# A change to a kernel

A Trainium2 kernel in raw Bass. Each change is traced through the code before it is run; then its result is given, and at the end why.

## The inputs

From the reference program:

~~~python
kernel_name = 'mk_gnn_resnorm_d1_gnn_r8_99b27d'
_drawn_inputs = setup_inputs
def setup_inputs(seed: int=0):
    np.random.seed(seed)
    _w = jnp.asarray
    def _rec_inputs():
        import jax
        import jax.numpy as jnp
        _gk = jax.random.key(seed)
        x = -0.0003713 + 1 * jax.random.normal(jax.random.fold_in(_gk, 1), (6250, 128), jnp.float32)
        _s = jax.random.randint(jax.random.fold_in(_gk, 2), (100000,), 0, 6250, jnp.int32)
        _d = jax.random.randint(jax.random.fold_in(_gk, 3), (100000,), 0, 6250, jnp.int32)
        _loop = jnp.arange(6250, dtype=jnp.int32)
        src = jnp.concatenate([_s, _d, _loop])
        dst = jnp.concatenate([_d, _s, _loop])
        _o = jnp.argsort(dst, stable=True)
        src = src[_o]
        dst = dst[_o]
        edge_attr_128 = 5.93493e-05 + 1.00006 * jax.random.normal(jax.random.fold_in(_gk, 11), (206250, 128), jnp.float32)
        return (x, src, dst, edge_attr_128)
    x, src, dst, edge_attr_128 = _rec_inputs()
    def _L0_gnn_setup():
        import jax, jax.numpy as jnp
        import numpy as np
        N_NODES = 12500
        N_EDGES = 75000
        HIDDEN = 128
        key = jax.random.key(seed)
        ks = jax.random.split(key, 12)
        s = 0.05
        x = jax.random.normal(ks[0], (N_NODES, HIDDEN), dtype=jnp.float32)
        edge_index = jax.random.randint(ks[1], (2, N_EDGES), 0, N_NODES, dtype=jnp.int64)
        edge_features = jax.random.normal(ks[2], (N_EDGES, HIDDEN), dtype=jnp.float32)
        global_feat = jax.random.normal(ks[3], (1, HIDDEN), dtype=jnp.float32)
        W_c = jax.random.normal(ks[4], (3 * HIDDEN, HIDDEN), dtype=jnp.float32) * s
        b_c = jnp.zeros((HIDDEN,), dtype=jnp.float32)
        W1 = jax.random.normal(ks[5], (HIDDEN, HIDDEN), dtype=jnp.float32) * s
        b1 = jnp.zeros((HIDDEN,), dtype=jnp.float32)
        W2 = jax.random.normal(ks[6], (HIDDEN, HIDDEN), dtype=jnp.float32) * s
        b2 = jnp.zeros((HIDDEN,), dtype=jnp.float32)
        W3 = jax.random.normal(ks[7], (HIDDEN, HIDDEN), dtype=jnp.float32) * s
        b3 = jnp.zeros((HIDDEN,), dtype=jnp.float32)
        return {'x': x, 'edge_index': edge_index, 'edge_features': edge_features, 'global_feat': global_feat, 'W_c': W_c, 'b_c': b_c, 'W1': W1, 'b1': b1, 'W2': W2, 'b2': b2, 'W3': W3, 'b3': b3}
    _L0_gnn_all = _L0_gnn_setup()
    _L0_gnn_in = {k: v for k, v in _L0_gnn_all.items() if k in ('global_feat', 'W_c', 'b_c', 'W1', 'b1', 'W2', 'b2', 'W3', 'b3')}
    del _L0_gnn_all
    return {'x': x, 'src': src, 'dst': dst, 'edge_attr_128': edge_attr_128, 'L0_gnn_global_feat': _L0_gnn_in['global_feat'], 'L0_gnn_W_c': _L0_gnn_in['W_c'], 'L0_gnn_b_c': _L0_gnn_in['b_c'], 'L0_gnn_W1': _L0_gnn_in['W1'], 'L0_gnn_b1': _L0_gnn_in['b1'], 'L0_gnn_W2': _L0_gnn_in['W2'], 'L0_gnn_b2': _L0_gnn_in['b2'], 'L0_gnn_W3': _L0_gnn_in['W3'], 'L0_gnn_b3': _L0_gnn_in['b3']}
def setup_inputs(seed=0):
    import zlib
    import numpy as np
    out = dict(_drawn_inputs(seed))
    spreads = {'L0_gnn_b_c': (0.0, 0.8),
     'L0_gnn_b1': (0.0, 0.8),
     'L0_gnn_b2': (0.0, 0.303),
     'L0_gnn_b3': (0.0, 0.1)}
    factors = {}
    for name, (base, spread) in spreads.items():
        noise = np.random.default_rng([zlib.crc32(name.encode()), seed]).standard_normal(out[name].shape)
        drawn = base * np.exp(spread * noise) if base else spread * noise
        out[name] = jnp.asarray(drawn.astype(out[name].dtype))
    for name, factor in factors.items():
        out[name] = (out[name] * factor).astype(out[name].dtype)
    return out
~~~

## The kernel

This version passes the check below. Parts that the changes do not touch are left out, as marked.

~~~python
import concourse.bass as bass
from concourse import mybir
from contextlib import ExitStack
def gnn_bucketed_edge_sum_mlp_layernorm(nc, x, xT, src, feats, glob, W_c, b_c, W1, b1, W2, b2, W3, b3, out):
    fp32, f16, i32 = mybir.dt.float32, mybir.dt.float16, mybir.dt.int32
    ALU = mybir.AluOpType
    ACT = mybir.ActivationFunctionType
    AX = mybir.AxisListType
    P = 128
    N, D = x.shape
    E = src.shape[0]
    TP = 128
    COLS = E // TP
    REST = E - COLS * TP
    TILES = COLS + 1
    ROWS = 3
    TPB = 2
    NBAT = TILES // TPB
    SLOTS = 120
    K = -(-N // P)
    KS = K + 1
    ROWF = D + 1
    BLK = ROWS * ROWF
    CB = 4
    XS = 4
    BODY = CB * XS
# ... lines 27 to 33 stand in the diff
    TURNS = JB // STREAMS
    HALF = JB // 2
    GAP = ROWS
# ... lines 37 to 43 stand in the diff
    TSHIFT = 9
    assert TROWS == 1 << TSHIFT
    STEPS = -(-((E + K * (STREAMS * GAP + TROWS - 1)) // TROWS) // MS) * MS
    SURE = -(-(E + K * STREAMS * GAP) // TROWS)
    MOST = (E + K * (STREAMS * GAP + TROWS - 1)) // TROWS
    SPARE = 512
    SPT = 12
    SPARES = -(-(MOST - SURE) // SPT)
# ... lines 52 to 54 left out
    ENDS = -(-KS // AT_ONCE)
    FILLS = SPARES + ENDS
    END_GAP = GAP - 1 + PIECE
    assert FILLS <= BODIES and PIECES % 32 == 0
    FAR = (SPT * SPARES + 1) * TROWS
    JUNK = (MOST + 2) * TROWS + FAR + STREAMS * SPARE
    DROWS = JUNK + P * PIECE
    UNIT = 3
    RUNITS = ROWF // UNIT
# ... lines 64 to 71 left out
    buckets = nc.dram_tensor("buckets", (DROWS, ROWF), fp32, kind="Internal").ap()
    units = buckets.rearrange("r (u w) -> (r u) w", w=UNIT)
# ... lines 74 to 76 left out
    with ctx:
        def sb(name, shape, dt=fp32):
            return ctx.enter_context(nc.sbuf_tensor(name, shape, dt))
        def sem(name):
            return ctx.enter_context(nc.semaphore(name))
# ... lines 82 to 88 left out
        block_no = sb("block_no", [P, P], f16)
# ... lines 90 to 102 left out
        arena_words = max(2 * TILES + TILES // 2 + XS * CB * TPB * ROWF + 4 * TPB * ROWS * SLOTS + STREAMS * BLK + 5 * JB + STEPS,
# ... lines 104 to 110 left out
        ids_i = carve(TILES, i32)
        local1 = carve(TILES)
        key16 = carve(TILES // 2, f16)
        feat = carve(XS * CB * TPB * ROWF).rearrange("p (s t f) -> p s t f", s=XS, f=ROWF)
        perm = carve(4 * TPB * ROWS * SLOTS).rearrange("p (s t n) -> p s t n", s=4, t=TPB)
        rows = carve(STREAMS * BLK).rearrange("p (s n) -> p s n", s=STREAMS)
        border = carve(JB)
        count_f = carve(JB)
        incl_f = carve(JB)
        tmp_f = carve(JB)
        whole16 = carve(JB // 2, f16)
        pair16 = carve(HALF // 2, f16)
# ... lines 123 to 133 stand in the diff
        small = sb("small", [P, 12])
        small_i = sb("small_i", [P, 2], i32)
        small16 = sb("small16", [P, 1], f16)
        gap_at = sb("gap_at", [P, STREAMS], i32)
# ... lines 138 to 140 left out
        fill_at = sb("fill_at", [P, FILLS])
        fill_now = sb("fill_now", [P, 1], i32)
        window = sb("window", [1, STEPS], i32)
        slot_f = sb("slot_f", [P, 2, CB * TPB])
        picked = sb("picked", [P, CB * TPB, K])
        reach = sb("reach", [P, RS, P], f16)
        index = sb("index", [P, XS, CB], i32)
# ... lines 148 to 191 left out
        ps = ctx.enter_context(nc.psum_tensor("ps", [P, 8, 512], fp32))
        CNT, BOFF, RISE, SMALL, PAIRS, WINDOW = 0, 2, 0, 6, 7, 3
        MOVED, RANK, GOTO = 0, 4, 6
# ... lines 195 to 225 left out
        places_made = sem("places_made")
# ... lines 227 to 242 left out
        feats_loaded = [sem(f"feats_loaded{s}") for s in range(XS)]
# ... lines 244 to 251 left out
        rows_ready = sem("rows_ready")
        reach_made = sem("reach_made")
        reach_used = sem("reach_used")
        index_ready = sem("index_ready")
# ... lines 256 to 262 stand in the diff
        apart_made = sem("apart_made")
        last_marked = sem("last_marked")
        summed = sem("summed")
        evicted = sem("evicted")
# ... lines 267 to 304 left out
        exp_done = [sem(f"exp{n}_done") for n in (1, 2)]
        log_done = [sem(f"log{n}_done") for n in (1, 2)]
        hidden = [sem(f"hidden{n}_ready") for n in (1, 2)]
        def wait(eng, s, value):
# ... lines 309 to 317 stand in the diff
            return min(CB, NBAT - c * CB)
        block = ctx.enter_context(nc.Block())
        @block.sync
        def _(sp):
            sp.dma_start(ids_i[0:TP, 0:COLS], src_v).then_inc(ids_loaded, 16)
            sp.wait_ge(pads_set, 1)
            sp.dma_start(ids_i[0:REST, COLS:TILES], src[COLS * TP:E].rearrange("(p t) -> p t", t=1))\
              .then_inc(ids_loaded, 16)
            def load(c, s):
                n = CB * TPB * ROWF
                sp.dma_start(feat[0:TP, s, :, :].rearrange("p t f -> p (t f)"), feats_v[:, bass.ds(c * n, n)])\
                  .then_inc(feats_loaded[s], 16)
            for s in range(XS):
                load(s, s)
            sp.wait_ge(zeros_set, 1)
# ... lines 333 to 340 stand in the diff
            for s in range(XS):
                reload(1, s)
            with sp.Fori(2, BODIES) as i:
# ... lines 344 to 349 stand in the diff
            s, n = c % XS, (NBAT - c * CB) * TPB - 1
            sp.dma_start(feat[0:REST, s, n, :], feats[COLS * TP:E, :]).then_inc(rest_loaded, 16)
# ... lines 352 to 359 stand in the diff
                             buckets[bass.ds(s * TROWS, TROWS), :].rearrange("(p r) f -> p (r f)", r=QR))\
                  .then_inc(members_loaded[m], 16)
            for m in range(MS):
                load_members(m, m)
            for c, (t0, nt) in enumerate(chunks):
                with sp.Fori(1 + c * TURN_X, 1 + (c + 1) * TURN_X if c < NCH - 1 else STEPS // MS) as i:
                    for m in range(MS):
                        sp.wait_ge(summed, i * MS + (m + 1 - MS))
                        load_members(i * MS + m, m)
                sp.dma_start(xt[:, t0 * NP_:(t0 + nt) * NP_], xT[:, t0 * NP_:(t0 + nt) * NP_])\
                  .then_inc(xt_loaded, 16)
            for c, (t0, nt) in enumerate(chunks):
                if c < NCH - 1:
                    sp.wait_ge(normed, t0 + nt)
                else:
                    sp.wait_ge(last_normed, nt)
                for a, b in ((0, 112), (112, NP_)):
                    sp.dma_start(out_v[a:b, t0:t0 + nt, :],
                                 xn[a:b, t0 * D:(t0 + nt) * D].rearrange("p (t f) -> p t f", f=D))\
                      .then_inc(out_sent, 16)
            sp.wait_ge(out_sent, 32 * NCH)
        @block.gpsimd
        def _(pool):
# ... lines 383 to 388 left out
            pool.memset(gap_rows[:, :], float(GAP)).then_inc(consts_set, 1)
            pool.memset(far_rows[:, :], -0.5 * ROWS).then_inc(consts_set, 1)
# ... lines 391 to 413 left out
            pool.memset(count_f[:, :], 0.0).then_inc(ones_set, 1)
# ... lines 415 to 420 left out
            for o in range(STREAMS):
                pool.indirect_dma_start(
                    units, bass.IndirectOffsetOnAxis(ap=gap_at[0:K, o:o + 1], axis=0),
                    zero_src[0:K, 0:(GAP if o < STREAMS - 1 else END_GAP) * ROWF], None).then_inc(scattered[o], 16)
            pool.wait_ge(last_zeroed, 16)
            def fill(i, n):
                pool.wait_ge(fill_taken, i + 1)
                if not isinstance(i, int):
                    pool.nop(nofuse=True)
                pool.indirect_dma_start(
                    units, bass.IndirectOffsetOnAxis(ap=fill_now[:, :], axis=0),
                    zero_src[:, 0:n * ROWF], None).then_inc(filled, 16)
            def scatter(i, k):
                s, b = k // CB % XS, k % CB
                o = k % STREAMS
# ... lines 436 to 461 stand in the diff
                scatter_body(i)
                fill(i, SPT * QR)
# ... lines 464 to 473 stand in the diff
                into = sums[:, bass.ds(first, P)]
                pool.wait_ge(evicted, s + 1)
                wait(pool, added, s)
                pool.nop(nofuse=True)
                pool.tensor_tensor(into, into, staged[:, m % 4, :], ALU.add).then_inc(added, 1)
            for m in range(MS):
                add_sums(m, m)
            with pool.Fori(1, STEPS // MS) as i:
                for m in range(MS):
                    add_sums(i * MS + m, m)
            def rstd(c):
# ... lines 485 to 489 left out
                pool.tensor_tensor(sq, r0, r0, ALU.mult).then_inc(newt_a, 1)
                pool.wait_ge(newt_a, c + 1)
                pool.tensor_tensor(br, sq, v, ALU.mult).then_inc(newt_b, 1)
                pool.wait_ge(newt_b, c + 1)
                pool.tensor_scalar(sq, br, -0.5, 1.5, ALU.mult, ALU.add).then_inc(newt_c, 1)
                pool.wait_ge(newt_c, c + 1)
                pool.tensor_tensor(r, sq, r0, ALU.mult).then_inc(rstd_ready, 1)
                pool.wait_ge(rstd_ready, c + 1)
                pool.wait_ge(mean_ready, c + 1)
                pool.tensor_tensor(br, less_mean[0:NP_, s, 0:nt], r, ALU.mult).then_inc(shift_ready, 1)
            def normalise(c):
                t0, nt = chunks[c]
                pool.wait_ge(shift_ready, c + 1)
                for t in range(nt):
                    part = xn[:, (t0 + t) * D:(t0 + t + 1) * D]
                    pool.tensor_scalar(part, part, newt[0:NP_, c % 2, 2, t:t + 1], newt[0:NP_, c % 2, 1, t:t + 1],
                                       ALU.mult, ALU.add).then_inc(normed, 1)
# ... lines 507 to 511 left out
        def _(dve):
# ... lines 513 to 516 left out
            for h in range(2):
# ... lines 518 to 521 left out
                dve.tensor_copy(key16[0:TP, a:b], local1.bitcast(i32)[0:TP, a:b]).then_inc(keys_made, 1)
            def masks():
# ... lines 524 to 530 left out
                dve.tensor_scalar(ident128_16[0:K, :], eye[0:K, 0:K], float(P), None, ALU.mult).then_inc(tables16_set, 1)
                for at_ in (0, ODD):
                    dve.tensor_copy(before16[:, at_:at_ + KS], tri[:, 0:KS]).then_inc(tables16_set, 1)
                    dve.memset(before16[:, at_ + KS:at_ + KS + 1], float(P)).then_inc(tables16_set, 1)
                    dve.tensor_tensor(differ[:, at_:at_ + KS + 1], eye[:, 0:KS + 1], ident[:, 0:KS + 1], ALU.subtract)\
                       .then_inc(tables16_set, 1)
            def mark_bucket(k):
                wait(dve, hot_counted, k - 2)
                dve.tensor_scalar(of_bucket[0:TP, k % 3, :], key16[0:TP, :], float(k), None, ALU.is_equal)\
                   .then_inc(hot_counts_made, 1)
            def hot(c, s):
                n = TPB * (CB if not isinstance(c, int) else chunk_batches(c))
                wait(dve, slot_made, c - 1)
                dve.tensor_tensor(hotc[0:TP, s % 2, :, :, :].rearrange("p b t k -> p (b t) k")[:, 0:n, :],
                                  keys_k[0:TP, :].unsqueeze(1).to_broadcast([TP, n, K]),
                                  key16[0:TP, bass.ds(c * (CB * TPB), n)].unsqueeze(2).to_broadcast([TP, n, K]),
                                  ALU.is_equal).then_inc(hot_made, 1)
            def slots(i, s):
                c = i * XS + s
                n = TPB * (CB if not isinstance(i, int) else chunk_batches(c))
                dve.wait_ge(ranked, c + 1)
                wait(dve, slot_made, c)
                dve.tensor_tensor(picked[0:TP, 0:n, :],
                                  hotc[0:TP, s % 2, :, :, :].rearrange("p b t k -> p (b t) k")[:, 0:n, :],
                                  ps[0:TP, RANK + s % 2, 0:n * K].rearrange("p (t k) -> p t k", k=K), ALU.mult)\
# ... lines 556 to 563 stand in the diff
                mark_bucket(k)
                if k == K // 3:
                    masks()
                if k == K // 2:
                    dve.tensor_scalar(local1[0:TP, :], key16[0:TP, :], float(-P), 1.0, ALU.mult, ALU.add).then_inc(local_a, 1)
                if k == K // 2 + 6:
                    dve.wait_ge(local_a, 1)
                    dve.tensor_tensor(local1[0:TP, :], local1[0:TP, :], ids_i[0:TP, :], ALU.add).then_inc(local_a, 1)
# ... lines 572 to 579 left out
            dve.tensor_copy(count_f[0:K, 0:HALF], ps[0:K, CNT, 0:HALF]).then_inc(counts_a, 1)
            dve.wait_ge(counts_a, 1)
            dve.wait_ge(counts_b, 1)
            dve.tensor_scalar(whole16[0:K, :], count_f[0:K, :], 1.0 / ROWS, 1024.0 + 1.0 / ROWS, ALU.mult, ALU.add)\
               .then_inc(thirds_a, 1)
            dve.wait_ge(thirds_a, 1)
            dve.tensor_scalar(whole16[0:K, :], whole16[0:K, :], -1024.0, None, ALU.add).then_inc(whole_made, 1)
            dve.wait_ge(masks_set, 4)
            ends = count_f[0:KS, JB - STREAMS:JB]
            dve.tensor_scalar(ends, ends, gap_rows[0:KS, :], None, ALU.add).then_inc(gaps_added, 1)
            dve.wait_ge(gaps_added, 1)
            by_list, incl_by_list = (a[0:KS, :].rearrange("p (c s) -> p s c", s=STREAMS) for a in (count_f, incl_f))
            for o in range(STREAMS):
                wait(dve, scanned, o)
                dve.tensor_tensor_scan(incl_by_list[:, o, :], tmp_f[0:KS, 0:TURNS], by_list[:, o, :],
                                       0.0 if o == 0 else incl_by_list[:, o - 1, TURNS - 1:TURNS],
                                       ALU.mult, ALU.add).then_inc(scanned, 1)
            dve.wait_ge(scanned, STREAMS)
# ... lines 598 to 606 left out
            dve.tensor_scalar(small[0:KS, 1:2], ps[0:KS, SMALL, 0:1], float(TROWS), far_rows[0:KS, :], ALU.mult, ALU.add)\
               .then_inc(base_made, 1)
            dve.tensor_scalar(small[0:KS, 2:3], ps[0:KS, SMALL, 0:1], float(TROWS), float(-GAP), ALU.mult, ALU.add)\
               .then_inc(base_made, 1)
            dve.wait_ge(base_made, 2)
            dve.tensor_scalar(gap_at[0:K, :], incl_f[0:K, JB - STREAMS:JB], small[0:K, 2:3], float(RUNITS),
                              ALU.add, ALU.mult).then_inc(gap_at_made, 1)
            dve.wait_ge(base_made, 2)
            dve.scalar_tensor_tensor(tmp_f[0:KS, :], incl_f[0:KS, :], small[0:KS, 1:2], count_f[0:KS, :],
                                     ALU.add, ALU.subtract).then_inc(places_a, 1)
            dve.wait_ge(iota_set, 9)
            dve.wait_ge(places_a, 1)
            dve.wait_ge(border_made, 2)
            dve.scalar_tensor_tensor(count_f[0:KS, :], border[0:KS, :], float(ROWS), tmp_f[0:KS, :],
                                     ALU.mult, ALU.add).then_inc(places_made, 1)
            dve.tensor_copy(small[0:KS, 5:6], small_i[0:KS, 0:1]).then_inc(base_a, 1)
            dve.wait_ge(base_a, 2)
            dve.tensor_tensor(small[0:KS, 3:4], small[0:KS, 0:1], small[0:KS, 5:6], ALU.add).then_inc(base_a, 1)
            dve.tensor_tensor(small[0:KS, 4:5], small[0:KS, 2:3], incl_f[0:KS, JB - 1:JB], ALU.add).then_inc(base_a, 1)
            dve.wait_ge(base_a, 4)
            eye = ident[0:KS, 1:KS + 1]
            dve.tensor_scalar(diagonal[0:KS, 0, :], eye, small[0:KS, 3:4], float(TROWS), ALU.mult, ALU.mult)\
               .then_inc(diagonal_made, 1)
            dve.tensor_scalar(diagonal[0:KS, 1, :], eye, small[0:KS, 4:5], None, ALU.mult).then_inc(diagonal_made, 1)
            slots(0, 0)
            for h, part in enumerate(halves(goto16)):
                rise = ps[:, RISE + h, 0:HALF]
                dve.wait_ge(rise_done, h + 1)
                dve.tensor_scalar(part, rise, 0.125, None, ALU.mult).then_inc(goto_a, 1)
                dve.wait_ge(goto_a, 2 * h + 1)
                dve.scalar_tensor_tensor(part[ODD:P, :], rise[ODD:P, :], 0.125, part[ODD:P, :], ALU.mult, ALU.subtract)\
# ... lines 638 to 644 stand in the diff
                dve.tensor_scalar(first_i[0:K, :], first_i[0:K, :], float(-P), -1.0, ALU.mult, ALU.add).then_inc(firsts_a, 1)
                dve.wait_ge(firsts_a, 2)
                dve.tensor_tensor(first_lo[0:K, :], first_i[0:K, :], at_, ALU.add).then_inc(firsts_made, 1)
            def zero_writes():
                dve.wait_ge(ends_copied, 1)
                dve.tensor_scalar(fill_at[:, 0:SPARES], spare_no[:, :], tile_ends[:, 0, K - 1:K], float(RUNITS),
                                  ALU.add, ALU.mult).then_inc(fill_at_made, 1)
                for q in range(AT_ONCE):
                    rows_ = slice(q * PIECES, (q + 1) * PIECES)
                    dve.tensor_scalar(end_f[rows_, 0, 0:KS], tile_ends[rows_, 0, :], back_no[rows_, :],
                                      float(q * PIECES * PIECE), ALU.add, ALU.add).then_inc(end_a, 1)
                dve.memset(end_f[:, 0, KS:ENDS * AT_ONCE], 0.0).then_inc(end_b, 1)
                dve.wait_ge(end_a, AT_ONCE)
                dve.scalar_tensor_tensor(end_f[:, 1, 0:KS], tile_ends[:, 1, :], float(GAP - 1), end_f[:, 0, 0:KS],
                                         ALU.add, ALU.is_le).then_inc(end_b, 1)
# ... lines 660 to 662 left out
                dve.tensor_tensor(end_f[:, 0, 0:KS], end_f[:, 0, 0:KS], end_f[:, 1, 0:KS], ALU.mult).then_inc(end_c, 1)
                dve.wait_ge(end_c, 1)
                for q in range(AT_ONCE):
                    rows_ = slice(q * PIECES, (q + 1) * PIECES)
                    dve.tensor_scalar(fill_at[rows_, SPARES:FILLS],
                                      end_f[rows_, 0, :].rearrange("p (j q) -> p j q", q=AT_ONCE)[:, :, q],
                                      junk_no[rows_, :], float(RUNITS), ALU.add, ALU.mult).then_inc(fill_at_made, 1)
            def permutation(i, k):
                c, s, b = i * XS + k // CB, k // CB % 2, k % CB
# ... lines 672 to 680 stand in the diff
                for t in range(TPB):
                    dve.tensor_scalar(perm[0:TP, b, t, :], slot_no[0:TP, :, :].rearrange("p r b -> p (r b)"),
                                      slot_f[0:TP, s, b * TPB + t:b * TPB + t + 1], None, ALU.is_equal)\
                       .then_inc(perm_made, 1)
            permutation(0, 0)
            permutation(0, 1)
            firsts()
            dve.wait_ge(base_a, 1)
            dve.tensor_scalar(starts16[0:KS, :], tile_no[0:KS, :], small[0:KS, 0:1], None, ALU.is_ge)\
               .then_inc(starts_made, 1)
            def place(i, k):
                last = isinstance(i, int)
                s, b = k // CB, k % CB
                c = i * XS + s
                if b == 0 and (not last or c + 2 < CHUNKS):
                    hot(c + 2, s + 2)
                if b == 2 and (not last or c + 1 < CHUNKS):
                    slots(i, s + 1)
                if not last or k + 2 < NBAT:
                    permutation(i, k + 2)
            def place_body(i):
                for k in range(BODY):
                    place(i, k)
            for g in range(BODY):
                place(0, g)
                if g == 1:
                    dve.wait_ge(window_done, 1)
                    dve.tensor_scalar(window[:, :], ps[0:1, WINDOW, 0:STEPS], -1.0, float(P), ALU.add, ALU.mult)\
# ... lines 709 to 714 left out
            def mark_nodes(s, m, turn):
                dve.wait_ge(members_loaded[m], turn * 16 + 16)
                wait(dve, summed, s - 3)
                for r in range(QR - 1):
                    last = dve.tensor_scalar(mark[:, m % 4, r, :], node_no[:, :],
                                             members[:, m, r * ROWF + D:(r + 1) * ROWF], None, ALU.is_equal)
                last.then_inc(marked, 1)
            def add_b3(t):
                part = xn[:, bass.ds(t * D, D)]
                dve.tensor_tensor(part, part, b3all[0:NP_, :], ALU.add).then_inc(xb_ready, 1)
# ... lines 725 to 735 left out
            def softplus(layer, c):
# ... lines 737 to 740 left out
                dve.scalar_tensor_tensor(act_h[:, layer, c % 2, 0:n], ps[:, (LIN1, LIN2)[layer] + c % 2, 0:n],
                                         (less_1, less_2)[layer][:, :], act_a[:, layer, c % 2, 0:n],
                                         ALU.max, ALU.add).then_inc(hidden[layer], 1)
            def residual(c):
                t0, nt = chunks[c]
                part = xn[:, t0 * D:(t0 + nt) * D]
# ... lines 747 to 749 left out
                dve.tensor_tensor(part, part, ps[0:NP_, LIN3 + c % 2, 0:nt * D], ALU.add).then_inc(resid_done, 1)
            def statistics(c):
# ... lines 752 to 756 left out
                wait(dve, shift_ready, c - 1)
# ... lines 758 to 777 left out
            dve.tensor_tensor(sq, r0, r0, ALU.mult).then_inc(last_a, 1)
            dve.wait_ge(last_a, 1)
            dve.tensor_tensor(br, sq, v, ALU.mult).then_inc(last_a, 1)
            dve.wait_ge(last_a, 2)
            dve.tensor_scalar(sq, br, -0.5, 1.5, ALU.mult, ALU.add).then_inc(last_a, 1)
            dve.wait_ge(last_a, 3)
            dve.tensor_tensor(r, sq, r0, ALU.mult).then_inc(last_a, 1)
            dve.wait_ge(last_a, 4)
            dve.wait_ge(mean_ready, NCH)
            dve.tensor_tensor(br, less_mean[0:NP_, s, 0:nt], r, ALU.mult).then_inc(last_a, 1)
            dve.wait_ge(last_a, 5)
            for t in range(nt):
                part = xn[:, (t0 + t) * D:(t0 + t + 1) * D]
                dve.tensor_scalar(part, part, last_newt[0:NP_, 2, t:t + 1], last_newt[0:NP_, 1, t:t + 1],
                                  ALU.mult, ALU.add).then_inc(last_normed, 1)
        @block.scalar
        def _(act):
# ... lines 795 to 805 left out
            act.activation(sums[:, :], zero_col[:, :].to_broadcast([P, KS * P]), ACT.Copy).then_inc(zeros_set, 1)
            act.wait_ge(hot_counted, K)
            act.wait_ge(ones_set, 9)
            act.activation(count_f[0:K, HALF:NBAT], ps[0:K, CNT + 1, 0:NBAT - HALF], ACT.Copy).then_inc(counts_b, 1)
            for h, part in enumerate(halves(border)):
                act.wait_ge(boff_done, h + 1)
                act.activation(part[:, :], ps[:, BOFF + h, 0:HALF], ACT.Copy, scale=-1.0, bias=0.5).then_inc(border_made, 1)
# ... lines 813 to 838 stand in the diff
            def set_locals(i, s):
                c = i * XS + s
                act.wait_ge(feats_loaded[s % XS], (i + s // XS) * 16 + 16)
                if isinstance(i, int) and c == CHUNKS - 1:
                    act.wait_ge(rest_loaded, 16)
                n = (CB if not isinstance(i, int) else chunk_batches(c)) * TPB
                if not isinstance(i, int):
                    act.nop(nofuse=True)
                act.activation(feat[0:TP, s % XS, 0:n, D], local1[0:TP, bass.ds(c * (CB * TPB), n)], ACT.Copy)\
                   .then_inc(locals_set, 1)
# ... lines 849 to 859 stand in the diff
                wait(act, filled, i * 16)
                if not isinstance(i, int):
                    act.nop(nofuse=True)
                act.activation(fill_now[:, :], fill_at[:, bass.ds(i, 1)], ACT.Copy).then_inc(fill_taken, 1)
            act.wait_ge(local_a, 2)
# ... lines 865 to 872 stand in the diff
                c = i * XS + s
# ... lines 874 to 884 stand in the diff
            take_fill(0)
            with act.Fori(1, FILLS) as i:
                for k in range(BODY):
                    take(i, k)
                    if k == 2 * CB:
                        take_fill(i)
            with act.Fori(FILLS, BODIES - 1) as i:
                for k in range(BODY):
                    take(i, k)
            for g in range((BODIES - 1) * BODY, NBAT):
# ... lines 895 to 898 left out
            act.activation(const_c[:, :], ps[:, 6, 0:1], ACT.Identity, bias=col_bc[:, :]).then_inc(const_c_ready, 1)
# ... lines 900 to 902 left out
            act.activation(const_1[:, :], ps[:, 6, 1:2], ACT.Identity, bias=col_b1[:, :]).then_inc(const_1_ready, 1)
            act.wait_ge(const_2_done, 1)
            act.activation(const_2[:, :], ps[:, 6, 2:3], ACT.Identity, bias=col_b2[:, :]).then_inc(const_2_ready, 1)
# ... lines 906 to 911 left out
            def log1p_exp(layer, c):
# ... lines 913 to 915 left out
                wait(act, hidden[layer], c - 1)
                z = ps[:, (LIN1, LIN2)[layer] + c % 2, 0:n]
                bias = (const_1, const_2)[layer]
                act.activation(a, z, ACT.Abs, bias=bias[:, :]).then_inc(abs_done[layer], 1)
# ... lines 920 to 922 left out
                act.activation(a, a, ACT.Ln, bias=1.0).then_inc(log_done[layer], 1)
            def guess_rstd(c):
# ... lines 925 to 928 left out
                wait(act, shift_ready, c - 1)
                act.activation(guess[0:NP_, c % 2, 0:nt], logv[0:NP_, c % 2, 0:nt], ACT.Exp, scale=-0.5)\
                   .then_inc(guess_ready, 1)
            def evict_sums(s, m):
                act.wait_ge(summed, s + 1)
                wait(act, added, s - 3)
                act.activation(staged[:, m % 4, :], ps[:, m, 0:P], ACT.Copy).then_inc(evicted, 1)
            def last_apart(s, m, turn):
                act.wait_ge(members_loaded[m], turn * 16 + 16)
                wait(act, last_marked, s - 1)
                act.activation(apart[:, m % 2, :], node_no[:, :], ACT.Abs, scale=-1.0,
                               bias=members[:, m, QR * ROWF - 1:QR * ROWF]).then_inc(apart_made, 1)
            def last_mark(s, m):
                act.wait_ge(apart_made, s + 1)
                wait(act, summed, s - 3)
# ... lines 944 to 972 left out
        def _(pe):
# ... lines 974 to 987 left out
            for h, part in enumerate(halves(whole16)):
                pe.matmul(ps[:, BOFF + h, 0:HALF], before16[0:K, :], part[0:K, :], start=True, stop=True)\
                  .then_inc(boff_done, 1)
            for odd in range(2):
                at_ = (1 - odd) * ODD
                mm = pe.matmul(ps[:, PAIRS, 0:HALF], tri_at16[0:K, at_:at_ + P],
# ... lines 994 to 998 left out
            def rank(i, s):
                c, s, i = i * XS + s, s % XS, i + s // XS
                nb = CB if not isinstance(c, int) else chunk_batches(c)
                n = nb * TPB * K
                pe.wait_ge(hot_made, c + 1)
                wait(pe, slot_made, c - 1)
                out_ = ps[0:TP, RANK + s % 2, 0:n].rearrange("p (b t k) -> p b t k", b=nb, t=TPB)
                hot_ = hotc[0:TP, s % 2, 0:nb, :, :]
                pe.matmul(ps[0:TP, RANK + s % 2, 0:n], tri16[0:TP, 0:TP], hot_.rearrange("p b t k -> p (b t k)"),
                          start=True, stop=False)
# ... lines 1009 to 1019 stand in the diff
                                   ident2_16[:, :, :].unsqueeze(2).to_broadcast([P, 2, TPB, K]), start=False,
                                   stop=(b + 2 == nb))
                mm.then_inc(ranked, 1)
            pe.wait_ge(boff1_made, 1)
            rank(0, 0)
            rank(0, 1)
            pe.wait_ge(places_made, 1)
            for h, part in enumerate(halves(count_f)):
                pe.matmul(ps[:, RISE + h, 0:HALF], differ[0:KS, :], part[0:KS, :], start=True, stop=True)\
                  .then_inc(rise_done, 1)
            pe.wait_ge(diagonal_made, 2)
            pe.matmul(ps[:, SMALL, 8:8 + 2 * KS], ones32[0:KS, :], diagonal[0:KS, :, :].rearrange("p a k -> p (a k)"),
                      start=True, stop=True).then_inc(ends_done, 1)
            def move(i, k):
                c, s, b = i * XS + k // CB, k // CB % XS, k % CB
                if b == 0:
                    pe.wait_ge(feats_loaded[s], (i + k // CB // XS) * 16 + 16)
                    pe.wait_ge(locals_set, c + 1)
                    if isinstance(i, int) and c == CHUNKS - 1:
                        pe.wait_ge(rest_loaded, 16)
                wait(pe, rows_ready, packed(i, k - 3))
                pe.wait_ge(perm_made, packed(i, k + 1) * TPB)
                for r in range(ROWS):
                    for t in range(TPB):
                        mm = pe.matmul(ps[0:SLOTS, MOVED + b, r * ROWF:(r + 1) * ROWF],
                                       perm[0:TP, b, t, r * SLOTS:(r + 1) * SLOTS], feat[0:TP, s, b * TPB + t, :],
                                       start=(t == 0), stop=(t == TPB - 1))
                mm.then_inc(moved, 1)
            def goto(i, k):
# ... lines 1049 to 1068 stand in the diff
                    pe.wait_ge(window_made, 1)
                work(0, g)
                if g == 0:
                    pe.wait_ge(starts_made, 1)
                    pe.wait_ge(border_made, 2)
                    pe.matmul(ps[0:1, WINDOW, 0:STEPS], ones16[0:KS, 0:1], starts16[0:KS, :], start=True, stop=True)\
                      .then_inc(window_done, 1)
            with pe.Fori(1, BODIES - 1) as i:
                for k in range(BODY):
                    work(i, k)
            for g in range((BODIES - 1) * BODY, NBAT):
# ... lines 1080 to 1084 left out
            for part in range(2):
                mm = pe.matmul(ps[:, 4, part * D:(part + 1) * D], wc[:, part, :], eye, start=True, stop=True)
# ... lines 1087 to 1102 left out
            def sum_members(s, m):
                pe.wait_ge(marked, s + 1)
                pe.wait_ge(last_marked, s + 1)
                wait(pe, evicted, s + 1 - MS)
# ... lines 1107 to 1115 left out
            def linear1(c):
                t0, nt = chunks[c]
                out1 = ps[:, LIN1 + c % 2, 0:nt * NP_]
                wait(pe, hidden[0], c - 1)
# ... lines 1120 to 1127 left out
            def linear2(c):
                n = chunks[c][1] * NP_
                pe.wait_ge(hidden[0], c + 1)
                wait(pe, hidden[1], c - 1)
                pe.matmul(ps[:, LIN2 + c % 2, 0:n], w2[:, :], act_h[:, 0, c % 2, 0:n], start=True, stop=True)\
                  .then_inc(lin_done[1], 1)
            def linear3(c):
                pe.wait_ge(hidden[1], c + 1)
                wait(pe, resid_done, c - 1)
# ... lines 1137 to 1167 left out
~~~

## The check

Each version is built for the chip and then run in the instruction-level simulator with its race detector on. The run must end, and the outputs must be finite and agree with the reference within bounds. A version can fail by a data race, a semaphore race, a deadlock, NaN or inf, wrong values, a read of memory that it has not written, or a refusal by the build. The simulator fills memory that was never written with NaN and refuses most reads of bytes that still belong to an earlier tile.

## Change 1, to the kernel above

~~~diff
--- before.py
+++ after.py
@@ -27,7 +27,9 @@
     RS = 8
     AHEAD = RS + 3
     BODIES = (NBAT - 1) // BODY
-    DIRECTS = BODIES - 1
+    PERIOD = 8
+    ND = BODY // PERIOD
+    DIRECTS = NBAT // PERIOD
     CHUNKS = -(-NBAT // CB)
     STREAMS = 2 * CB
     JB = -(-NBAT // STREAMS) * STREAMS
@@ -37,7 +39,7 @@
     ODD = 64
     assert NBAT * TPB == TILES and NBAT - HALF <= HALF <= 512
     assert (TP * TPB + K * (ROWS - 1)) // ROWS <= SLOTS <= P and ROWS * ROWF <= 512
-    assert ROWS == 3
+    assert ROWS == 3 and PERIOD % CB == 0 and BODY % PERIOD == 0
     MS = 8
     QR = 4
     TROWS = QR * P
@@ -123,11 +125,11 @@
         starts16 = carve(-(-STEPS // 2), f16)[:, 0:STEPS]
         assert at[0] <= arena_words + 64
         goto16 = sb("goto16", [P, JB], f16)
-        first_i = sb("first_i", [P, BODIES], i32)
-        first_hi = sb("first_hi", [P, BODIES], f16)
-        first_lo = sb("first_lo", [P, BODIES], f16)
+        first_i = sb("first_i", [P, DIRECTS], i32)
+        first_hi = sb("first_hi", [P, DIRECTS], f16)
+        first_lo = sb("first_lo", [P, DIRECTS], f16)
         ident128_16 = sb("ident128_16", [P, K], f16)
-        direct_at = sb("direct_at", [P, TPB], i32)
+        direct_at = sb("direct_at", [P, ND, TPB], i32)
         hotc = sb("hotc", [P, 2, CB, TPB, K], f16)
         of_bucket = sb("of_bucket", [P, 3, TILES], f16)
         to_bucket = sb("to_bucket", [P, 2 * K - 1], f16)
@@ -256,7 +258,7 @@
         firsts_a = sem("firsts_a")
         firsts_made = sem("firsts_made")
         direct_ready = sem("direct_ready")
-        direct_landed = sem("direct_landed")
+        direct_landed = [sem(f"direct_landed{d}") for d in range(ND)]
         scattered = [sem(f"scattered{o}") for o in range(STREAMS)]
         members_loaded = [sem(f"members_loaded{s}") for s in range(MS)]
         marked = sem("marked")
@@ -309,9 +311,13 @@
             if not isinstance(value, int) or value > 0:
                 eng.wait_ge(s, value)
         def packed(i, k):
-            return i * (BODY - 1) + (k - min(k // BODY, DIRECTS))
+            return i * (BODY - ND) + (k - k // PERIOD)
         def is_direct(k):
-            return k % BODY == BODY - 1 and k < DIRECTS * BODY
+            return k % PERIOD == PERIOD - 1
+        def directs(i, k):
+            return i * ND + k // PERIOD
+        def ends_direct(s):
+            return (s + 1) * CB % PERIOD == 0
         def halves(a):
             return [a[:, h * HALF:(h + 1) * HALF] for h in range(2)]
         def chunk_batches(c):
@@ -333,8 +339,8 @@
             sp.dma_start(buckets[MOST * TROWS:STEPS * TROWS, :].rearrange("(p r) f -> p (r f)", p=P),
                          zero_src[:, 0:(STEPS - MOST) * QR * ROWF]).then_inc(last_zeroed, 16)
             def reload(i, s):
-                if s == XS - 1:
-                    sp.wait_ge(direct_landed, i * (16 * TPB))
+                if ends_direct(s):
+                    sp.wait_ge(direct_landed[s * CB // PERIOD], i * (16 * TPB))
                 else:
                     sp.wait_ge(moved, packed(i, (s + 1 - XS) * CB))
                 load(i * XS + s, s)
@@ -344,6 +350,8 @@
                 for s in range(XS):
                     reload(i, s)
             for c in range(BODIES * XS, CHUNKS):
+                if ends_direct(c):
+                    sp.wait_ge(direct_landed[c % XS * CB // PERIOD], c // XS * (16 * TPB))
                 sp.wait_ge(moved, packed(0, (c + 1 - XS) * CB))
                 if c < CHUNKS - 1:
                     load(c, c % XS)
@@ -352,8 +360,9 @@
             sp.dma_start(feat[0:TP, s, 0:n, :].rearrange("p t f -> p (t f)"), feats_v[:, (COLS - n) * ROWF:COLS * ROWF])\
               .then_inc(feats_loaded[s], 16)
             for o in range(STREAMS):
-                sp.wait_ge(scattered[o], (len(range(o, NBAT, STREAMS)) - (DIRECTS if o == STREAMS - 1 else 0)) * 16 + 16)
-            sp.wait_ge(direct_landed, DIRECTS * 16 * TPB)
+                sp.wait_ge(scattered[o], (0 if is_direct(o) else len(range(o, NBAT, STREAMS))) * 16 + 16)
+            for d in range(ND):
+                sp.wait_ge(direct_landed[d], len(range(d, DIRECTS, ND)) * 16 * TPB)
             sp.wait_ge(filled, 16 * FILLS)
             def load_members(s, m):
                 sp.dma_start(members[:, m, :],
@@ -436,26 +445,28 @@
                 if b == 0:
                     pool.wait_ge(index_ready, i * XS + (k // CB + 1))
                 pool.wait_ge(rows_ready, packed(i, k + 1))
-                if isinstance(i, int) and k < STREAMS:
+                if isinstance(i, int) and i == 0 and k < STREAMS:
                     pool.wait_ge(scattered[o], 16)
                 if not isinstance(i, int):
                     pool.nop(nofuse=True)
                 pool.indirect_dma_start(
                     units, bass.IndirectOffsetOnAxis(ap=index[0:SLOTS, s, b:b + 1], axis=0),
                     rows[0:SLOTS, o, :], None).then_inc(scattered[o], 16)
-            def scatter_direct(i):
-                pool.wait_ge(direct_ready, i + 1)
-                pool.wait_ge(scattered[STREAMS - 1], i * 16 + 32)
+            def scatter_direct(i, k):
+                d = k // PERIOD % ND
+                pool.wait_ge(direct_ready, directs(i, k) + 1)
                 if not isinstance(i, int):
                     pool.nop(nofuse=True)
                 for t in range(TPB):
                     pool.indirect_dma_start(
-                        units, bass.IndirectOffsetOnAxis(ap=direct_at[0:TP, t:t + 1], axis=0),
-                        feat[0:TP, XS - 1, (CB - 1) * TPB + t, :], None).then_inc(direct_landed, 16)
-            def scatter_body(i):
-                for k in range(BODY - 1):
-                    scatter(i, k)
-                scatter_direct(i)
+                        units, bass.IndirectOffsetOnAxis(ap=direct_at[0:TP, d, t:t + 1], axis=0),
+                        feat[0:TP, k // CB % XS, (CB - 1) * TPB + t, :], None).then_inc(direct_landed[d], 16)
+            def scatter_body(i, n=BODY):
+                for k in range(n):
+                    if is_direct(k):
+                        scatter_direct(i, k)
+                    else:
+                        scatter(i, k)
             scatter_body(0)
             fill(0, SPT * QR)
             with pool.Fori(1, SPARES) as i:
@@ -464,10 +475,9 @@
             with pool.Fori(SPARES, FILLS) as i:
                 scatter_body(i)
                 fill(i, PIECE)
-            with pool.Fori(FILLS, DIRECTS) as i:
+            with pool.Fori(FILLS, BODIES) as i:
                 scatter_body(i)
-            for g in range(DIRECTS * BODY, NBAT):
-                scatter(0, g)
+            scatter_body(BODIES, NBAT - BODIES * BODY)
             pool.wait_ge(window_made, 1)
             def add_sums(s, m):
                 first = pool.value_load(window[0:1, bass.ds(s, 1)], min_val=0, max_val=(KS - 1) * P)
@@ -556,8 +566,8 @@
                    .then_inc(picked_made, 1)
                 dve.wait_ge(picked_made, c + 1)
                 wait(dve, perm_made, packed(i, (s - 1) * CB) * TPB)
-                if s % XS == 1:
-                    wait(dve, direct_ready, i if not isinstance(i, int) else min((c - 1) // XS, DIRECTS))
+                if ends_direct(s - 2):
+                    wait(dve, direct_ready, directs(i, (s - 1) * CB))
                 dve.tensor_reduce(slot_f[0:TP, s % 2, 0:n], picked[0:TP, 0:n, :], AX.X, ALU.add).then_inc(slot_made, 1)
             dve.wait_ge(keys_made, 2)
             for k in range(K):
@@ -638,7 +648,7 @@
                    .then_inc(goto_a, 1)
             def firsts():
                 dve.wait_ge(places_made, 1)
-                at_ = count_f[0:K, 0:BODIES * BODY].rearrange("p (i k) -> p i k", k=BODY)[:, :, BODY - 1]
+                at_ = count_f[0:K, 0:DIRECTS * PERIOD].rearrange("p (i k) -> p i k", k=PERIOD)[:, :, PERIOD - 1]
                 dve.tensor_scalar(first_i[0:K, :], at_, 1.0 / P, None, ALU.mult).then_inc(firsts_a, 1)
                 dve.wait_ge(firsts_a, 1)
                 dve.tensor_copy(first_hi[0:K, :], first_i[0:K, :]).then_inc(firsts_made, 1)
@@ -672,9 +682,9 @@
                 if b == 0:
                     dve.wait_ge(slot_made, c + 1)
                 if is_direct(k):
-                    turn = i + k // BODY
-                    wait(dve, direct_landed, turn * (16 * TPB))
-                    dve.tensor_scalar(direct_at[0:TP, :], slot_f[0:TP, s, b * TPB:(b + 1) * TPB], float(RUNITS), None,
+                    d, turn = k // PERIOD % ND, i + k // BODY
+                    wait(dve, direct_landed[d], turn * (16 * TPB))
+                    dve.tensor_scalar(direct_at[0:TP, d, :], slot_f[0:TP, s, b * TPB:(b + 1) * TPB], float(RUNITS), None,
                                       ALU.mult).then_inc(direct_ready, 1)
                     return
                 wait(dve, moved, packed(i, k - 3))
@@ -813,26 +823,29 @@
             act.wait_ge(boff_done, 3)
             act.activation(pair16[:, :], ps[:, PAIRS, 0:HALF], ACT.Identity, scale=float(ROWS), bias=1.0)\
                .then_inc(boff1_made, 1)
-            def reached(g, r):
-                wait(act, reach_used, g + 1 - RS)
-                if not isinstance(g, int):
+            def reached(i, k):
+                if is_direct(k):
+                    return
+                wait(act, reach_used, packed(i, k - RS) + 1)
+                if not isinstance(i, int):
                     act.nop(nofuse=True)
-                act.activation(reach[:, r, 0:SLOTS], block_no[:, 0:SLOTS], ACT.Sign, bias=border[:, bass.ds(g, 1)])\
-                   .then_inc(reach_made, 1)
-            def indices(c, s, turn, body):
-                n = CB if not isinstance(c, int) else chunk_batches(c)
-                act.wait_ge(reach_used, c * CB + n)
+                act.activation(reach[:, k % RS, 0:SLOTS], block_no[:, 0:SLOTS], ACT.Sign,
+                               bias=border[:, bass.ds(i * BODY + k, 1)]).then_inc(reach_made, 1)
+            def indices(i, s):
+                c, s, i, turn = i * XS + s, s % XS, i + s // XS, i * (XS // 2) + s // 2
+                n = CB - 1 if ends_direct(s) else CB
+                if isinstance(c, int):
+                    n = min(n, chunk_batches(c))
+                act.wait_ge(reach_used, packed(i, s * CB + n))
                 if not isinstance(c, int) or c >= XS:
-                    for b in range(CB - s % 2):
+                    for b in range(n):
                         act.wait_ge(scattered[s % 2 * CB + b], turn * 16)
-                    if s == 1:
-                        act.wait_ge(scattered[STREAMS - 1], 16 + body * 16)
                 act.activation(index[0:SLOTS, s, 0:n], ps[0:SLOTS, GOTO + s % 2, 0:n], ACT.Identity,
                                scale=4.0 * RUNITS, bias=part_row[0:SLOTS, :]).then_inc(index_ready, 1)
             act.wait_ge(border_made, 2)
             act.wait_ge(iota_set, 9)
             for g in range(RS):
-                reached(g, g % RS)
+                reached(0, g)
             act.wait_ge(ends_done, 1)
             act.activation(tile_ends[:, :, :].rearrange("p a k -> p (a k)"), ps[:, SMALL, 8:8 + 2 * KS], ACT.Copy)\
                .then_inc(ends_copied, 1)
@@ -849,11 +862,7 @@
             def take_rows(i, k):
                 o, turn = k % STREAMS, i * (BODY // STREAMS) + k // STREAMS
                 act.wait_ge(moved, packed(i, k + 1))
-                if o == STREAMS - 1:
-                    body = i + k // BODY
-                    wait(act, direct_landed, body * (16 * TPB))
-                    wait(act, scattered[o], body * 16 + (32 if k % BODY == BODY - 1 else 16))
-                elif not isinstance(i, int) or turn:
+                if not isinstance(i, int) or turn:
                     act.wait_ge(scattered[o], turn * 16 + 16)
                 act.activation(rows[0:SLOTS, o, :], ps[0:SLOTS, MOVED + k % CB, 0:BLK], ACT.Copy).then_inc(rows_ready, 1)
             def take_fill(i):
@@ -865,8 +874,8 @@
             for c in range(XS - 2):
                 set_locals(0, c)
             for g in range(RS, AHEAD):
-                reached(g, g % RS)
-            indices(0, 0, 0, 0)
+                reached(0, g)
+            indices(0, 0)
             def take(i, k):
                 ends = isinstance(i, int)
                 s, b = k // CB, k % CB
@@ -874,11 +883,11 @@
                 if b == CB - 1 and (not ends or c + XS - 2 < CHUNKS):
                     set_locals(i, s + (XS - 2))
                 if b == 1 and (not ends or c + 1 < CHUNKS):
-                    indices(c + 1, (s + 1) % XS, i * (XS // 2) + (s + 1) // 2, i + (s + 1) // XS)
+                    indices(i, s + 1)
                 if not is_direct(k):
                     take_rows(i, k)
                 if not ends or k + AHEAD < NBAT:
-                    reached(i * BODY + (k + AHEAD), (k + AHEAD) % RS)
+                    reached(i, k + AHEAD)
             for k in range(BODY):
                 take(0, k)
             act.wait_ge(fill_at_made, 1 + AT_ONCE)
@@ -1009,11 +1018,11 @@
                 for t in range(1, TPB):
                     for before in range(t):
                         pe.matmul(out_[:, :, t, :], ones16[0:TP, 0:TP], hot_[:, :, before, :], start=False, stop=False)
-                if s == XS - 1 and not (isinstance(i, int) and i >= DIRECTS):
-                    body = i
+                if ends_direct(s) and nb == CB:
+                    first = directs(i, s * CB)
                     pe.wait_ge(firsts_made, 2)
                     for part, table in ((first_hi, ident128_16[0:K, :]), (first_lo, ident2_16[0:K, 0, :])):
-                        pe.matmul(out_[:, CB - 1, :, :], part[0:K, bass.ds(body, 1)].to_broadcast([K, TP]),
+                        pe.matmul(out_[:, CB - 1, :, :], part[0:K, bass.ds(first, 1)].to_broadcast([K, TP]),
                                   table.unsqueeze(1).to_broadcast([K, TPB, K]), start=False, stop=False)
                 for b in range(0, nb, 2):
                     mm = pe.matmul(out_[:, b:b + 2, :, :], pair16[:, bass.ds(c * (CB // 2) + b // 2, 1)].to_broadcast([P, TP]),
@@ -1049,20 +1058,21 @@
                 c, s, b = i * XS + k // CB, k // CB % 2, k % CB
                 if b == 0:
                     wait(pe, index_ready, c - 1)
-                pe.wait_ge(reach_made, i * BODY + (k + 1))
+                pe.wait_ge(reach_made, packed(i, k + 1))
                 pe.matmul(ps[0:SLOTS, GOTO + s, b:b + 1], reach[:, k % RS, 0:SLOTS],
                           goto16[:, bass.ds(i * BODY + k, 1)], start=True, stop=True).then_inc(reach_used, 1)
             pe.wait_ge(ends_copied, 1)
             pe.wait_ge(goto_a, 4)
             for k in range(RS):
-                goto(0, k)
+                if not is_direct(k):
+                    goto(0, k)
             def work(i, k):
                 last = isinstance(i, int)
                 if k % CB == 1 and (not last or k // CB + 2 < CHUNKS):
                     rank(i, k // CB + 2)
                 if not is_direct(k):
                     move(i, k)
-                if not last or k + RS < NBAT:
+                if not is_direct(k + RS) and (not last or k + RS < NBAT):
                     goto(i, k + RS)
             for g in range(BODY):
                 if g == 3:
~~~

### Trace

1. The diff, in order:
   - Constants: `PERIOD`=8, `ND`=2, `DIRECTS = NBAT // PERIOD`; new assert.
   - `first_i/hi/lo` are widened to DIRECTS columns; `direct_at` becomes [P, ND, TPB].
   - `direct_landed` becomes a list of two semaphores.
   - Helpers `packed`, `is_direct`, `directs`, `ends_direct`.
   - sync: `reload`, tail loads and the final waits on `scattered` and `direct_landed`.
   - gpsimd: `scatter`, `scatter_direct`, `scatter_body`, loop bounds and tail.
   - vector: the `direct_ready` wait in `slots`, the stride of `firsts`, the direct branch of `permutation`.
   - scalar: `reached`, `indices`, `take_rows`, `take`.
   - tensor: the `firsts` term of `rank` moves from s == XS-1 to every `ends_direct(s)`; `goto` counts are packed and skip direct batches.

2. Numbers. E=206250, COLS=1611, REST=42, TILES=1612, NBAT=806. K=49, KS=50, BODY=16, BODIES=50, STREAMS=8, JB=808, CHUNKS=202. DIRECTS=100, the direct batches being 7, 15, ..., 799. The tail is batches 800 to 805, none direct. The asserts hold: 8%4=0 and 16%8=0.

3. Do the packed counts hold? `packed(i,k)` = 14i + k - k//8. For batch 16 it gives 14, both as (1,0) and as (0,16). For a negative argument, `packed(i, k - 3)` at k=0 gives 14i-3+1 = 14i-2. The non-direct batches below 16i-3 number 16i-3-(2i-1) = 14i-2. The counts agree.

4. Stream 7 now consists only of direct batches. `take_rows` never sees o=7, and `scattered[7]` stays at 16 from the zero write. The final wait is `(0 if is_direct(o) else ...) * 16 + 16` = 16 for o=7 and 101*16+16 for o=0 (batches 0, 8, ..., 800). For o=6 there are 100 batches (6 to 798), so 1616. `direct_landed[d]` reaches 50*32 for each d. All are reachable on paper.

5. Does dropping the direct scatter's wait on `scattered[STREAMS - 1]` expose an overwrite? A packed block writes three rows and may spill past its real rows. Stream 7 no longer has such blocks, and stream 6 spills into its own gap. The zero write of stream 7 starts at its real end (`incl_f` minus GAP), after all rows the direct scatters name there. No overlap with direct rows follows from the printed lines.

6. Operands of `firsts`: `count_f[0:K, 0:800]` viewed as (100, 8), column 7, gives 100 values for the 100 columns. `first_i` is about 240000/128, under 2048, so f16 holds it exactly. Growth is 50*(4+2+2) = 400 bytes plus 8 for `direct_at`: small. One more semaphore is added.

7. `rank` indices. For s=1, `first` = 2i; for s=3, 2i + 12//8 = 2i+1. Chunk 199 (i=49, s=3) reads column 99, in range. Chunk 201 has s=1 but nb=2, so `nb == CB` is false and it is skipped. Indices are right.

8. `reload`: s=1 waits `direct_landed[4//8=0]` and s=3 waits `direct_landed[1]`, each for i*32, meaning the direct scatter from that slot in the previous body has landed. Earlier packed batches of the slot are read by matmuls before; the direct scatter of batch 7 is issued in Pool program order after a wait `rows_ready` >= packed(k+1) for batch 6, so those moves are done. This closes.

9. `slots`: for s=1, `ends_direct(-1)`: 0%8=0 is true, and the wait is `directs(0,0)` = 0, skipped. For s=3 it waits `directs(i,8)` = 2i+1, so `slot_f` half 1 is free once batch 7's `direct_at` is written. This closes.

10. When is the new wait of `rank` first executed? The tensor block prints:
   - `pe.wait_ge(boff1_made, 1)`, `rank(0, 0)`, `rank(0, 1)`
   - `pe.wait_ge(places_made, 1)`
   - the matmuls into RISE with `.then_inc(rise_done, 1)`.
   
   In the old code the `firsts` branch needed s == 3, first reached from `work` long after. Now `rank(0, 1)` has s=1, `ends_direct(1)` is 2*4%8 == 0, true, and nb=4=CB. So TensorE executes `pe.wait_ge(firsts_made, 2)` inside `rank(0, 1)`, before any `rise_done` increment.

11. Who raises `firsts_made`? Only `firsts()`, twice: after `first_hi` and after `first_lo`. Its single printed call on the vector queue comes after `permutation(0, 0)` and `permutation(0, 1)`. Before those the vector queue runs `slots(0, 0)` and then, for h in 0 and 1, `dve.wait_ge(rise_done, h + 1)`. `firsts` is also defined after that loop, so no left-out earlier line can call it.

12. Can VectorE pass `rise_done` >= 1? The increment is on a RISE matmul behind `rank(0, 1)` on the tensor queue. Sequencer waits stand in program order on each engine, so TensorE sits at `firsts_made` >= 2 with value 0. `slots(0, 0)` passes, since `rank(0, 0)` gave `ranked`=1 and has s=0 without the new wait. VectorE then sits at `rise_done` >= 1 with value 0. The cycle is TensorE `rank(0,1)` -> `firsts()` on VectorE -> `rise_done` -> TensorE after `rank(0,1)`. No other printed engine increments either semaphore; a queue never skips its own wait. The Trainium skill's hang page names an unsatisfiable set of semaphore waits as a usual cause of a hang.

13. Remaining places, briefly. In `indices`, n=3 for s odd matches that `goto` never writes column 3 there, and `scatter` never uses it. `reached` with RS=8 keeps slot 7 unused, and `packed(i, k - 8)+1` is the previous use of the slot. The `goto` prologue skips batch 7. Nothing here fails before the cycle.

14. Weighing. The scatter and count arithmetic looks consistent. The wait on `firsts_made` in the prologue's `rank(0, 1)` closes a two-engine cycle that no schedule avoids, before the first body begins and before any packed or direct scatter. The forecast is that the run stops in deadlock.

Verdict before the run: it deadlocks (chance of passing: 3 in 100).

### Result

The version deadlocked.

~~~text
DeadlockException: Deadlock detected!
simulate(): machine quiescent with 38 timeline(s) still parked — deadlock:
  core 0 I-1678: parked on SemWait { wait: SyncWait { sync_type: semaphore, id: 162, ant_name: Some("index_ready"), wait_mode: sem_ge_imm, wait_value: Some(1), wait_reg: None }, receive_overhead_ns: 8 }
  core 0 I-2947: parked on SemWait { wait: SyncWait { sync_type: semaphore, id: 131, ant_name: Some("rise_done"), wait_mode: sem_ge_imm, wait_value: Some(1), wait_reg: None }, receive_overhead_ns: 7 }
  core 0 I-3882: parked on SemWait { wait: SyncWait { sync_type: semaphore, id: 138, ant_name: Some("ends_done"), wait_mode: sem_ge_imm, wait_value: Some(1), wait_reg: None }, receive_overhead_ns: 8 }
[cut]
~~~

## Trying a fix

Steps 10 to 12 found this fault: the message parks a wait for `rise_done` at 1, and those for `ends_done` and `index_ready` stand downstream; the rest is cut. A repair must issue the RISE matmuls before `rank(0, 1)` asks for `firsts_made` at 2.

~~~diff
--- before.py
+++ after.py
@@ -1032,5 +1032,4 @@
             pe.wait_ge(boff1_made, 1)
             rank(0, 0)
-            rank(0, 1)
             pe.wait_ge(places_made, 1)
             for h, part in enumerate(halves(count_f)):
@@ -1040,4 +1039,5 @@
             pe.matmul(ps[:, SMALL, 8:8 + 2 * KS], ones32[0:KS, :], diagonal[0:KS, :, :].rearrange("p a k -> p (a k)"),
                       start=True, stop=True).then_inc(ends_done, 1)
+            rank(0, 1)
             def move(i, k):
                 c, s, b = i * XS + k // CB, k // CB % XS, k % CB
~~~

After the move, `firsts()` needs only `rank(0, 0)`, the places and both RISE matmuls, all issued earlier. `ranked` keeps its order, and its value 2 is first needed by `slots(0, 1)` inside `place(0, 2)`. Bank 5 is touched by neither RISE nor SMALL. The risk is a fault the deadlock hid: the direct scatters no longer wait for the zero write of stream 7, and the packed counts have never run. The printed ranges and counts agree, so a pass is likelier. Chance of passing: 82 in 100.

The patched version passed the check.

The run confirms that the deadlock is gone, and no hidden fault showed; the patched version was not run on a chip. The patch cures the cycle and keeps the whole change. It gives up the chance to start `rank(0, 1)` before `places_made`. "A repair must issue the RISE matmuls before" is false: apart from its own `firsts_a`, `firsts()` waits only for `places_made`, so calling it ahead of the `rise_done` waits would likely do too (not run).

## Why change 1 failed

The rule comes from the code: a wait holds back everything later on its own queue, so an increment needed by one engine must not stand behind a wait for something that this engine issues later. Before the change, `if s == XS - 1` kept both prologue calls of `rank` out of the `firsts` branch, so the late `firsts()` was safe. A chip would hang too, since the hang page lists unsatisfiable semaphore waits as a cause.

The trace in hindsight. The forecast of the trace was right, and steps 10 to 12 decided it.

The recounts hold: 806 batches, 100 direct ones, `packed(1, 0)` = 14, final values 1632 for stream 0 and 1616 for stream 6, column 99 for chunk 199.

Step 5 rests partly on layout arithmetic in left-out lines. The patched version keeps the changed scatter, count and index code of steps 3 to 9 and 13, so its pass settles those doubts for the simulator on the checked inputs. The trace named no second fault, and the run showed none.

To carry over. When a condition around a wait is widened inside a helper that is also called in a prologue, evaluate it for each prologue call. Then check that the increment it needs is not queued behind a wait on something that this engine issues later.
